# Rebalancing the pipelined conv kernel: DVE takes the first difference planes, Pool issues part of the window DMAs, the gate/finish steps move later, and the last window gets its own buffer

A Trainium2 kernel in raw Bass, reviewed for correctness before it was run.

## The reference

~~~python
import numpy as np
import jax
import jax.numpy as jnp
def _softmax(x, axis=-1):
    return jax.nn.softmax(x, axis=axis)
def _gelu(x):
    return jax.nn.gelu(x, approximate=True)
def _silu(x):
    return jax.nn.silu(x)
def _sigmoid(x):
    return jax.nn.sigmoid(x)
def _layernorm(x, axis=-1, eps=1e-05):
    m = jnp.mean(x, axis=axis, keepdims=True)
    v = jnp.var(x, axis=axis, keepdims=True)
    return (x - m) / jnp.sqrt(v + eps)
def _scatter_add(tgt, idx, src, axis=0):
    return tgt.at[idx].add(src)
def _segment_sum(src, seg, n):
    return jax.ops.segment_sum(src, seg, n)
kernel_name = 'mk_conv_seq_d2_conv_nchw32_r4_3a845d'
def setup_inputs(seed: int=0):
    np.random.seed(seed)
    _w = jnp.asarray
    def _rec_inputs():
        import jax
        import jax.numpy as jnp
        _gk = jax.random.key(seed)
        x = 7.22e-05 + 1 * jax.random.normal(jax.random.fold_in(_gk, 1), (16, 32, 32, 32), jnp.float32)
        return x
    x = _rec_inputs()
    def _L0_conv_setup():
        import jax, jax.numpy as jnp
        import numpy as np
        B, C, H, W = (16, 32, 32, 32)
        K = 8
        HP, WP = (H // K, W // K)
        P = HP * WP
        key = jax.random.key(seed)
        k1, k2 = jax.random.split(key)
        x = jax.random.normal(k1, (B, C, H, W), dtype=jnp.float32)
        g_weight = jax.random.normal(k2, (C * P, C * P), dtype=jnp.float32) * (1.0 / np.sqrt(C * P))
        return {'x': x, 'g_weight': g_weight}
    _L0_conv_all = _L0_conv_setup()
    _L0_conv_in = {k: v for k, v in _L0_conv_all.items() if k in ('g_weight',)}
    del _L0_conv_all
    def _L1_conv_setup():
        import jax, jax.numpy as jnp
        import numpy as np
        from jax import lax
        SHIFTS = (1, 3)
        DN = ('NCHW', 'OIHW', 'NCHW')
        def _diff_kernels(C):
            w1 = np.array([[[-1, 0, 0], [0, 1, 0], [0, 0, 0]], [[0, -1, 0], [0, 1, 0], [0, 0, 0]], [[0, 0, -1], [0, 1, 0], [0, 0, 0]], [[0, 0, 0], [-1, 1, 0], [0, 0, 0]]], dtype=np.float32)
            w1 = w1.reshape(4, 1, 3, 3)
            w2 = w1[:, :, ::-1, ::-1].copy()
            k1 = jnp.asarray(np.tile(w1, (C, 1, 1, 1)))
            k2 = jnp.asarray(np.tile(w2, (C, 1, 1, 1)))
            return (k1, k2)
        def _dwconv(x, w, dilation, groups):
            return lax.conv_general_dilated(x, w, window_strides=(1, 1), padding='SAME', rhs_dilation=(dilation, dilation), feature_group_count=groups, dimension_numbers=DN)
        def _spatial_attention(cen):
            B, C, H, W = cen.shape
            k1, k2 = _diff_kernels(C)
            outs = []
            for shift in SHIFTS:
                o1 = _dwconv(cen, k1, shift, C)
                o2 = _dwconv(cen, k2, shift, C)
                prod = (o1 * o2).reshape(B, C, 4, H, W)
                outs.append(jnp.min(prod, axis=2))
            out = jnp.stack(outs, axis=-1)
            return jnp.max(out, axis=-1) + jnp.mean(out, axis=-1)
        key = jax.random.key(seed)
        k1, k2, k3 = jax.random.split(key, 3)
        B, C, H, W = (8, 32, 64, 64)
        cen = jax.random.normal(k1, (B, C, H, W), dtype=jnp.float32)
        mask = jnp.ones((B, 1, H, W), dtype=jnp.float32)
        dw_weight = jax.random.normal(k2, (C, 1, 3, 3), dtype=jnp.float32) * 0.1
        pw_weight = jax.random.normal(k3, (C, C, 1, 1), dtype=jnp.float32) * 0.1
        return {'cen': cen, 'mask': mask, 'dw_weight': dw_weight, 'pw_weight': pw_weight}
    _L1_conv_all = _L1_conv_setup()
    _L1_conv_in = {k: v for k, v in _L1_conv_all.items() if k in ('mask', 'dw_weight', 'pw_weight')}
    del _L1_conv_all
    return {'x': x, 'L0_conv_g_weight': _L0_conv_in['g_weight'], 'L1_conv_mask': _L1_conv_in['mask'], 'L1_conv_dw_weight': _L1_conv_in['dw_weight'], 'L1_conv_pw_weight': _L1_conv_in['pw_weight']}
def reference(x, L0_conv_g_weight, L1_conv_mask, L1_conv_dw_weight, L1_conv_pw_weight):
    import jax
    import jax.numpy as jnp
    def _L0_conv_ref(x, g_weight):
        import jax, jax.numpy as jnp
        import numpy as np
        B, C, H, W = (16, 32, 32, 32)
        K = 8
        HP, WP = (H // K, W // K)
        P = HP * WP
        n, c, Hh, Ww = x.shape
        k = K
        hp, wp = (Hh // k, Ww // k)
        p = hp * wp
        residual = x
        xp = x.reshape(n, c, hp, k, wp, k).transpose(0, 1, 2, 4, 3, 5)
        xf = xp.reshape(n, c * p, k, k)
        out = jnp.einsum('oi,nikj->nokj', g_weight, xf)
        out = out.reshape(n, c, hp, wp, k, k).transpose(0, 1, 2, 4, 3, 5).reshape(n, c, Hh, Ww)
        return out + residual
    def _L1_conv_ref(cen, mask, dw_weight, pw_weight):
        import jax, jax.numpy as jnp
        import numpy as np
        from jax import lax
        SHIFTS = (1, 3)
        DN = ('NCHW', 'OIHW', 'NCHW')
        def _diff_kernels(C):
            w1 = np.array([[[-1, 0, 0], [0, 1, 0], [0, 0, 0]], [[0, -1, 0], [0, 1, 0], [0, 0, 0]], [[0, 0, -1], [0, 1, 0], [0, 0, 0]], [[0, 0, 0], [-1, 1, 0], [0, 0, 0]]], dtype=np.float32)
            w1 = w1.reshape(4, 1, 3, 3)
            w2 = w1[:, :, ::-1, ::-1].copy()
            k1 = jnp.asarray(np.tile(w1, (C, 1, 1, 1)))
            k2 = jnp.asarray(np.tile(w2, (C, 1, 1, 1)))
            return (k1, k2)
        def _dwconv(x, w, dilation, groups):
            return lax.conv_general_dilated(x, w, window_strides=(1, 1), padding='SAME', rhs_dilation=(dilation, dilation), feature_group_count=groups, dimension_numbers=DN)
        def _spatial_attention(cen):
            B, C, H, W = cen.shape
            k1, k2 = _diff_kernels(C)
            outs = []
            for shift in SHIFTS:
                o1 = _dwconv(cen, k1, shift, C)
                o2 = _dwconv(cen, k2, shift, C)
                prod = (o1 * o2).reshape(B, C, 4, H, W)
                outs.append(jnp.min(prod, axis=2))
            out = jnp.stack(outs, axis=-1)
            return jnp.max(out, axis=-1) + jnp.mean(out, axis=-1)
        C = cen.shape[1]
        out = lax.stop_gradient(_spatial_attention(cen))
        g = _dwconv(out, dw_weight, 1, C)
        g = lax.conv_general_dilated(g, pw_weight, (1, 1), 'SAME', dimension_numbers=DN)
        out_mask = jax.nn.sigmoid(g)
        return cen * out_mask + cen
    def _gn(v, G=16, eps=1e-05):
        B_, C_, H_, W_ = v.shape
        g = v.reshape(B_, G, C_ // G, H_, W_)
        m = jnp.mean(g, axis=(2, 3, 4), keepdims=True)
        s = jnp.var(g, axis=(2, 3, 4), keepdims=True)
        return ((g - m) / jnp.sqrt(s + eps)).reshape(v.shape)
    def _ln_c(v, eps=1e-06):
        m = jnp.mean(v, axis=1, keepdims=True)
        s = jnp.var(v, axis=1, keepdims=True)
        return (v - m) / jnp.sqrt(s + eps)
    def _ln_t(v, eps=1e-05):
        m = jnp.mean(v, axis=-1, keepdims=True)
        s = jnp.var(v, axis=-1, keepdims=True)
        return (v - m) / jnp.sqrt(s + eps)
    def _to_tokens(v):
        B_, C_, H_, W_ = v.shape
        return v.reshape(B_, C_, H_ * W_).transpose(0, 2, 1)
    def _from_tokens(t, like):
        B_, C_, H_, W_ = like.shape
        return t.transpose(0, 2, 1).reshape(B_, C_, H_, W_)
    x = _L0_conv_ref(x, L0_conv_g_weight)
    x = _L1_conv_ref(x, L1_conv_mask, L1_conv_dw_weight, L1_conv_pw_weight)
    return x
_drawn_inputs = setup_inputs
def setup_inputs(seed=0):
    import zlib
    import numpy as np
    out = dict(_drawn_inputs(seed))
    spreads = {}
    factors = {}
    for name, (base, spread) in spreads.items():
        noise = np.random.default_rng([zlib.crc32(name.encode()), seed]).standard_normal(out[name].shape)
        drawn = base * np.exp(spread * noise) if base else spread * noise
        out[name] = jnp.asarray(drawn.astype(out[name].dtype))
    for name, factor in factors.items():
        out[name] = (out[name] * factor).astype(out[name].dtype)
    return out
~~~

## The kernel before

This version passed the check below.

~~~python
import concourse.bass as bass
from concourse import mybir
from contextlib import ExitStack
def build(nc, x, g_weight, dw_weight, pw_weight, out):
    f32 = mybir.dt.float32
    ALU = mybir.AluOpType
    ACT = mybir.ActivationFunctionType
    N, C, H, W = x.shape
    QUADS = 4
    P = QUADS * C
    G = N // QUADS
    K = 8
    HP, WP = H // K, W // K
    BANK = 512
    PAD = 3
    CW = W + 2 * PAD
    AW = W + 2
    TAPS = 3
    SHIFTS = (1, 3)
    DIRS = ((1, 1), (1, 0), (1, -1), (0, 1))
    ND = len(DIRS)
    PLANES = [(s * dy, s * dx) for s in SHIFTS for dy, dx in DIRS]
    NP = len(PLANES)
    SLOT = (0, 1, 2, 0, 1, 1, 0, 2)
    SLOTS = 3
    T = HP + 1
    S_ROWS = [(max(0, K * t - PAD), min(H, K * (t + 1) - PAD)) for t in range(T)]
    V_ROWS = [(max(0, K * t - PAD - 1), min(H, K * (t + 1) - PAD - 1)) for t in range(T)]
    V_ROWS[T - 1] = (V_ROWS[T - 1][0], H)
    gw_v = g_weight.rearrange("(o w) i -> o (w i)", w=WP)
    x_v = x.rearrange("n c (h k) x -> (c h) n (k x)", h=HP)
    dw_v = dw_weight.rearrange("c one i j -> c i (one j)")
    pw_v = pw_weight.rearrange("o c a b -> o (c a b)")
    out_v = out.rearrange("(g q) c y x -> (q c) g (y x)", q=QUADS)
    with ExitStack() as ctx:
        def sb(name, shape):
            return ctx.enter_context(nc.sbuf_tensor(name, shape, f32))
        def sem(name):
            return ctx.enter_context(nc.semaphore(name))
        early = sb("early", [P, N * K * W + 2 * WP * C * HP * WP])
        x_sb = early[:, 0:N * K * W].rearrange("p (n f) -> p n f", n=N)
        w_at = N * K * W
        w_sb = early[:, w_at:w_at + WP * C * HP * WP].rearrange("p (m i k) -> p m k i", m=WP, k=WP)
        wt_at = w_at + WP * C * HP * WP
        wT = early[:, wt_at:wt_at + WP * WP * P].rearrange("p (k m o) -> p k m o", k=WP, m=WP)
        wT_h = early[:, wt_at:wt_at + WP * WP * P].rearrange("p (k m c h) -> p k m h c", k=WP, m=WP, h=HP)
        window = early[0:TAPS * C, 0:QUADS * G * K * AW].rearrange("p (q g f) -> p q g f", q=QUADS, g=G)
        stage = [early[:, wt_at + i * G * K * W:wt_at + (i + 1) * G * K * W] for i in range(2)]
        cen = sb("cen", [P, G, H + 2 * PAD, CW])
        att = sb("att", [P, G, H + 2, AW])
        u = [sb(f"u{j}", [P, G, (H if dy else K) + dy, W + abs(dx)]) for j, (dy, dx) in enumerate(PLANES)]
        m1 = sb("m1", [P, G * K * W])
        m3 = sb("m3", [P, G * K * W])
        eye = sb("eye", [P, (2 * WP - 1) * P])
        pw_sb = sb("pw_sb", [C, TAPS, C])
        dw_sb = sb("dw_sb", [TAPS * C, TAPS])
        wc = sb("wc", [TAPS * C, TAPS, C])
        slots = ctx.enter_context(nc.psum_tensor("slots", [P, SLOTS * 2 * BANK], f32))
        acc = ctx.enter_context(nc.psum_tensor("acc", [P, 2 * BANK], f32))
        w_loaded = sem("w_loaded")
        x_loaded = sem("x_loaded")
        taps_loaded = sem("taps_loaded")
        window_loaded = sem("window_loaded")
        stored = [sem("stored_0"), sem("stored_1")]
        eye_zeroed = sem("eye_zeroed")
        eye_ready = sem("eye_ready")
        cen_padded = sem("cen_padded")
        att_padded = sem("att_padded")
        w_turned = sem("w_turned")
        wT_ready = sem("wT_ready")
        pw_repeated = sem("pw_repeated")
        pw_turned = sem("pw_turned")
        wc_ready = sem("wc_ready")
        mixed = sem("mixed")
        cen_ready = sem("cen_ready")
        u_ready = sem("u_ready")
        u_copied = sem("u_copied")
        multiplied = sem("multiplied")
        compared = sem("compared")
        weighed = sem("weighed")
        att_ready = sem("att_ready")
        convolved = sem("convolved")
        sigmoid_ready = sem("sigmoid_ready")
        gate_ready = sem("gate_ready")
        gated = sem("gated")
        def rows(t):
            return S_ROWS[t][1] - S_ROWS[t][0]
        def u_new(j, t):
            dy = PLANES[j][0]
            r0, r1 = S_ROWS[t]
            return (r0 + (dy if t else 0), r1 + dy)
        def u_rows(j, r0, r1, col, t):
            base = 0 if PLANES[j][0] else S_ROWS[t][0]
            return u[j][:, :, r0 - base:r1 - base, col:col + W]
        def here(j, t):
            return u_rows(j, *S_ROWS[t], max(0, -PLANES[j][1]), t)
        def ahead(j, t):
            dy, dx = PLANES[j]
            r0, r1 = S_ROWS[t]
            return u_rows(j, r0 + dy, r1 + dy, max(0, dx), t)
        def packed(ap, n_rows):
            return ap[:, 0:G * n_rows * W].rearrange("p (g y x) -> p g y x", g=G, x=W)
        def slot(j, t):
            return slots[:, SLOT[j] * 2 * BANK:SLOT[j] * 2 * BANK + G * rows(t) * W]
        def slot_px(j, t):
            return slot(j, t).rearrange("p (g y x) -> p g y x", g=G, x=W)
        def n_compared(j, t):
            return NP * t - 2 * t + (ND - 1) * (j // ND) + j % ND
        def wait_slot(eng, j, t):
            before = [i for i in range(j) if SLOT[i] == SLOT[j]]
            if not before and t == 0:
                eng.wait_ge(wc_ready, 1)
                return
            i, t = (before[-1], t) if before else (max(i for i in range(NP) if SLOT[i] == SLOT[j]), t - 1)
            if i == NP - 1:
                eng.wait_ge(att_ready, t + 1)
            elif i % ND == 0:
                eng.wait_ge(multiplied, NP * t + i + 1)
            else:
                eng.wait_ge(compared, n_compared(i, t))
        block = ctx.enter_context(nc.Block())
        @block.sync
        def _(sp):
            sp.dma_start(early[:, w_at:wt_at], gw_v).then_inc(w_loaded, 16)
            sp.dma_start(x_sb, x_v).then_inc(x_loaded, 16)
            sp.dma_start(pw_sb[:, 0, :], pw_v).then_inc(taps_loaded, 16)
            for i in range(TAPS):
                sp.dma_start(dw_sb[C * i:C * (i + 1), :], dw_v[:, i, :]).then_inc(taps_loaded, 16)
            def store(t):
                r0, r1 = V_ROWS[t]
                sp.wait_ge(gated, t + 1)
                sp.dma_start(out_v[:, :, r0 * W:r1 * W],
                             stage[t % 2][:, 0:G * (r1 - r0) * W].rearrange("p (g f) -> p g f", g=G)
                             ).then_inc(stored[t % 2], 16)
            sp.wait_ge(att_padded, 1)
            sp.wait_ge(mixed, 2 * HP)
            for t in range(T):
                if t >= 1:
                    store(t - 1)
                    sp.wait_ge(convolved, t)
                sp.wait_ge(att_ready, t + 1)
                r0, r1 = V_ROWS[t]
                for i in range(TAPS):
                    for q in range(QUADS):
                        sp.dma_start(
                            window[C * i:C * (i + 1), q, :, 0:(r1 - r0) * AW],
                            att[C * q:C * (q + 1), :, r0 + i:r1 + i, :].rearrange("p g y x -> p g (y x)"),
                        ).then_inc(window_loaded, 16)
            store(T - 1)
            sp.wait_ge(stored[0], 16 * ((T + 1) // 2))
            sp.wait_ge(stored[1], 16 * (T // 2))
        @block.gpsimd
        def _(pool):
            nc.gpsimd.memset(eye[:], 0.0).then_inc(eye_zeroed, 1)
            pool.wait_ge(eye_zeroed, 1)
            mid = eye[:, (WP - 1) * P:WP * P]
            nc.gpsimd.affine_select(out=mid, in_=mid, compare_op=ALU.not_equal, fill=1.0, base=0,
                                    pattern=[[-1, P]], channel_multiplier=1).then_inc(eye_ready, 1)
            for edge in (att[:, :, 0, :], att[:, :, H + 1, :], att[:, :, 1:H + 1, 0], att[:, :, 1:H + 1, W + 1]):
                last = nc.gpsimd.memset(edge, 0.0)
            last.then_inc(att_padded, 1)
            pool.wait_ge(cen_padded, 1)
            for t in range(T):
                pool.wait_ge(cen_ready, min(2 * HP, 2 * (t + 1)))
                for j, (dy, dx) in enumerate(PLANES):
                    r0, r1 = u_new(j, t)
                    left = min(0, dx)
                    wide = W + abs(dx)
                    if dy == 0 and t >= 1:
                        pool.wait_ge(multiplied, NP * (t - 1) + j + 1)
                    base = 0 if dy else S_ROWS[t][0]
                    nc.gpsimd.tensor_tensor(
                        u[j][:, :, r0 - base:r1 - base, :],
                        cen[:, :, PAD + r0:PAD + r1, PAD + left:PAD + left + wide],
                        cen[:, :, PAD + r0 - dy:PAD + r1 - dy, PAD + left - dx:PAD + left - dx + wide],
                        ALU.subtract).then_inc(u_ready, 1)
        @block.scalar
        def _(act):
            def move_mixed(half):
                h = half // 2
                if half == 0:
                    act.wait_ge(cen_padded, 1)
                act.wait_ge(mixed, half + 1)
                for w in (2 * (half % 2), 2 * (half % 2) + 1):
                    last = nc.scalar.activation(
                        cen[:, :, PAD + K * h:PAD + K * (h + 1), PAD + K * w:PAD + K * (w + 1)],
                        acc[:, w * G * K * K:(w + 1) * G * K * K].rearrange("p (g y x) -> p g y x", g=G, x=K),
                        ACT.Copy)
                last.then_inc(cen_ready, 1)
            def copy_ahead(j, t):
                act.wait_ge(u_ready, NP * t + j + 1)
                wait_slot(act, j, t)
                nc.scalar.activation(slot_px(j, t), ahead(j, t), ACT.Copy).then_inc(u_copied, 1)
            def gate(t):
                n = G * (V_ROWS[t][1] - V_ROWS[t][0]) * W
                act.wait_ge(convolved, t + 1)
                nc.scalar.activation(acc[:, 0:n], acc[:, 0:n], ACT.Sigmoid).then_inc(sigmoid_ready, 1)
                act.wait_ge(sigmoid_ready, t + 1)
                nc.scalar.activation(acc[:, 0:n], acc[:, 0:n], ACT.Copy, bias=1.0).then_inc(gate_ready, 1)
            between = {0: {3: 2, 5: 3}, 1: {1: 4, 3: 5, 5: 6, 6: 7}}
            move_mixed(0)
            move_mixed(1)
            for t in range(T):
                for j in range(NP):
                    copy_ahead(j, t)
                    if j in between.get(t, {}):
                        move_mixed(between[t][j])
                if 1 <= t < T - 1:
                    gate(t - 1)
            gate(T - 2)
            gate(T - 1)
        @block.vector
        def _(dve):
            for edge in (cen[:, :, 0:PAD, :], cen[:, :, PAD + H:, :],
                         cen[:, :, PAD:PAD + H, 0:PAD], cen[:, :, PAD:PAD + H, PAD + W:]):
                last = nc.vector.memset(edge, 0.0)
            last.then_inc(cen_padded, 1)
            dve.wait_ge(eye_ready, 1)
            for k in range(WP):
                dve.wait_ge(w_turned, k + 1)
                nc.vector.tensor_tensor(
                    wT[:, k].rearrange("p m o -> p (m o)"), slots[:, k * BANK:(k + 1) * BANK],
                    eye[:, (WP - 1 - k) * P:(2 * WP - 1 - k) * P], ALU.add).then_inc(wT_ready, 1)
            dve.wait_ge(taps_loaded, 16 * (1 + TAPS))
            for i in range(1, TAPS):
                nc.vector.tensor_copy(pw_sb[:, i, :], pw_sb[:, 0, :]).then_inc(pw_repeated, 1)
            dve.wait_ge(pw_turned, 1)
            for i in range(TAPS):
                last = nc.vector.tensor_scalar(wc[:, i, :], slots[0:TAPS * C, 4 * BANK:4 * BANK + C],
                                               dw_sb[:, i:i + 1], -0.5, ALU.mult, ALU.mult)
            last.then_inc(wc_ready, 1)
            def multiply(j, t):
                dve.wait_ge(u_copied, NP * t + j + 1)
                if j % ND == 0:
                    m = (m1, m3)[j // ND]
                    nc.vector.tensor_tensor(packed(m, rows(t)), slot_px(j, t), here(j, t),
                                            ALU.mult).then_inc(multiplied, 1)
                else:
                    nc.vector.tensor_tensor(slot_px(j, t), slot_px(j, t), here(j, t),
                                            ALU.mult).then_inc(multiplied, 1)
            def compare(j, t, done):
                n = G * rows(t) * W
                m = (m1, m3)[j // ND]
                dve.wait_ge(multiplied, done)
                if j % ND > 1:
                    dve.wait_ge(compared, n_compared(j, t) - 1)
                dst = slot(j, t) if j == NP - 1 else m[:, 0:n]
                nc.vector.tensor_tensor(dst, slot(j, t), m[:, 0:n], ALU.max).then_inc(compared, 1)
            def finish(t):
                r0, r1 = V_ROWS[t]
                dve.wait_ge(gate_ready, t + 1)
                if t >= 2:
                    dve.wait_ge(stored[t % 2], 16 * (t // 2))
                nc.vector.tensor_tensor(packed(stage[t % 2], r1 - r0), packed(acc, r1 - r0),
                                        cen[:, :, PAD + r0:PAD + r1, PAD:PAD + W],
                                        ALU.mult).then_inc(gated, 1)
            for t in range(T):
                for what, j in (("m", 0), ("m", 1), ("m", 2), ("x", 1), ("m", 3), ("x", 2), ("m", 4), ("x", 3),
                                ("m", 5), ("m", 6), ("x", 5), ("m", 7), ("x", 6), ("x", 7)):
                    if what == "m":
                        multiply(j, t)
                    else:
                        compare(j, t, NP * t + j + 1)
                n = G * rows(t) * W
                dve.wait_ge(compared, n_compared(NP - 1, t))
                nc.vector.scalar_tensor_tensor(m3[:, 0:n], m1[:, 0:n], 3.0, slot(NP - 1, t), ALU.mult,
                                               ALU.add).then_inc(weighed, 1)
                nc.vector.scalar_tensor_tensor(slot(NP - 1, t), slot(NP - 1, t), 3.0, m1[:, 0:n], ALU.mult,
                                               ALU.add).then_inc(weighed, 1)
                if 1 <= t < T - 1:
                    finish(t - 1)
                r0, r1 = S_ROWS[t]
                dve.wait_ge(weighed, 2 * (t + 1))
                nc.vector.tensor_tensor(att[:, :, 1 + r0:1 + r1, 1:1 + W], slot_px(NP - 1, t),
                                        packed(m3, rows(t)), ALU.min).then_inc(att_ready, 1)
            finish(T - 2)
            finish(T - 1)
        @block.tensor
        def _(pe):
            pe.wait_ge(eye_ready, 1)
            pe.wait_ge(w_loaded, 16)
            ident = eye[:, (WP - 1) * P:WP * P]
            for k in range(WP):
                for m in range(WP):
                    at = (k * WP + m) * P
                    last = nc.tensor.transpose(slots[:, at:at + P], w_sb[:, m, k], ident)
                last.then_inc(w_turned, 1)
            pe.wait_ge(pw_repeated, TAPS - 1)
            nc.tensor.transpose(slots[0:TAPS * C, 4 * BANK:4 * BANK + C],
                                pw_sb[:].rearrange("p i c -> p (i c)"), ident[0:C, 0:C]).then_inc(pw_turned, 1)
            pe.wait_ge(wT_ready, WP)
            pe.wait_ge(x_loaded, 16)
            x_q = early[:, 0:N * K * W].rearrange("p (g q k w j) -> p q w g k j", g=G, q=QUADS, k=K, w=WP)
            for h in range(HP):
                for w in range(WP):
                    half = 2 * h + w // 2
                    if w % 2 == 0 and half >= 2:
                        pe.wait_ge(cen_ready, half - 1)
                    for k in range(WP):
                        for q in range(QUADS):
                            last = nc.tensor.matmul(
                                acc[C * q:C * (q + 1), w * G * K * K:(w + 1) * G * K * K],
                                wT_h[:, k, w, h], x_q[:, q, k],
                                start=k == 0, stop=k == WP - 1)
                    if w % 2:
                        last.then_inc(mixed, 1)
            pe.wait_ge(wc_ready, 1)
            pe.wait_ge(cen_ready, 2 * HP)
            for t in range(T):
                n_rows = V_ROWS[t][1] - V_ROWS[t][0]
                n_img = BANK // (n_rows * W)
                if t >= 1:
                    pe.wait_ge(gated, t)
                pe.wait_ge(window_loaded, 16 * TAPS * QUADS * (t + 1))
                for b in range(G // n_img):
                    for i in range(TAPS):
                        for q in range(QUADS):
                            src = window[:, q, b * n_img:(b + 1) * n_img, 0:n_rows * AW].rearrange(
                                "p g (y x) -> p g y x", x=AW)[:, :, :, i:i + W]
                            last = nc.tensor.matmul(acc[C * q:C * (q + 1), b * BANK:(b + 1) * BANK],
                                                    wc[:, i, :], src, start=i == 0, stop=i == TAPS - 1)
                last.then_inc(convolved, 1)
_INS = ['x', 'L0_conv_g_weight', 'L1_conv_dw_weight', 'L1_conv_pw_weight']
_OUTS = [((16, 32, 32, 32), 'float32')]
def kernel(**inputs):
    import numpy as _np
    import concourse.bacc as _bacc
    from concourse import mybir as _mybir
    from concourse.bass_utils import run_bass_kernel_spmd as _run
    nc = _bacc.Bacc("TRN2", target_bir_lowering=False, num_devices=1)
    arrays, args = {}, []
    for name in _INS:
        a = _np.ascontiguousarray(inputs[name])
        arrays[f"in_{name}_dram"] = a
        args.append(nc.dram_tensor(f"in_{name}_dram", a.shape, _mybir.dt.from_np(a.dtype), kind="ExternalInput").ap())
    for i, (shape, dtype) in enumerate(_OUTS):
        dt = _mybir.dt.from_np(_np.dtype(dtype))
        args.append(nc.dram_tensor(f"out_{i}_dram", shape, dt, kind="ExternalOutput").ap())
    build(nc, *args)
    r = _run(nc, [arrays], core_ids=[0])
    return r.results[0]["out_0_dram"]
~~~

## The change

The change shortens the critical path of the banded attention and convolution pipeline. DVE computes the first two difference planes of band 0 while Pool starts on the others, and the ACT moves of mixed data are issued earlier. Gate and finish for a band now run two bands later, in the middle of the loop body, so that neither engine stalls on the convolution. The last two bands' window DMAs are split between SP and Pool, and the last window has its own columns of `early`, so its load need not wait for the previous convolution.

~~~diff
--- before.py
+++ after.py
@@ -23,8 +23,10 @@
     NP = len(PLANES)
     SLOT = (0, 1, 2, 0, 1, 1, 0, 2)
     SLOTS = 3
     T = HP + 1
+    POOL_FROM = T - 2
+    DVE_PLANES = 2
     S_ROWS = [(max(0, K * t - PAD), min(H, K * (t + 1) - PAD)) for t in range(T)]
     V_ROWS = [(max(0, K * t - PAD - 1), min(H, K * (t + 1) - PAD - 1)) for t in range(T)]
     V_ROWS[T - 1] = (V_ROWS[T - 1][0], H)
     gw_v = g_weight.rearrange("(o w) i -> o (w i)", w=WP)
@@ -36,17 +38,21 @@
         def sb(name, shape):
             return ctx.enter_context(nc.sbuf_tensor(name, shape, f32))
         def sem(name):
             return ctx.enter_context(nc.semaphore(name))
-        early = sb("early", [P, N * K * W + 2 * WP * C * HP * WP])
+        in_window = [QUADS * G * (v1 - v0) * AW for v0, v1 in V_ROWS]
+        window_at = [0] * (T - 1) + [max(in_window)]
+        stage_at = max(window_at[-1] + in_window[-1], N * K * W + WP * C * HP * WP)
+        early = sb("early", [P, stage_at + 2 * G * K * W])
         x_sb = early[:, 0:N * K * W].rearrange("p (n f) -> p n f", n=N)
         w_at = N * K * W
         w_sb = early[:, w_at:w_at + WP * C * HP * WP].rearrange("p (m i k) -> p m k i", m=WP, k=WP)
         wt_at = w_at + WP * C * HP * WP
         wT = early[:, wt_at:wt_at + WP * WP * P].rearrange("p (k m o) -> p k m o", k=WP, m=WP)
         wT_h = early[:, wt_at:wt_at + WP * WP * P].rearrange("p (k m c h) -> p k m h c", k=WP, m=WP, h=HP)
-        window = early[0:TAPS * C, 0:QUADS * G * K * AW].rearrange("p (q g f) -> p q g f", q=QUADS, g=G)
-        stage = [early[:, wt_at + i * G * K * W:wt_at + (i + 1) * G * K * W] for i in range(2)]
+        window = [early[0:TAPS * C, at:at + n].rearrange("p (q g f) -> p q g f", q=QUADS, g=G)
+                  for at, n in zip(window_at, in_window)]
+        stage = [early[:, stage_at + i * G * K * W:stage_at + (i + 1) * G * K * W] for i in range(2)]
         cen = sb("cen", [P, G, H + 2 * PAD, CW])
         att = sb("att", [P, G, H + 2, AW])
         u = [sb(f"u{j}", [P, G, (H if dy else K) + dy, W + abs(dx)]) for j, (dy, dx) in enumerate(PLANES)]
         m1 = sb("m1", [P, G * K * W])
@@ -59,9 +65,10 @@
         acc = ctx.enter_context(nc.psum_tensor("acc", [P, 2 * BANK], f32))
         w_loaded = sem("w_loaded")
         x_loaded = sem("x_loaded")
         taps_loaded = sem("taps_loaded")
-        window_loaded = sem("window_loaded")
+        window_loaded = [sem("window_loaded"), sem("last_window_loaded")]
+        window_loaded_pool = [sem("window_loaded_pool"), sem("last_window_loaded_pool")]
         stored = [sem("stored_0"), sem("stored_1")]
         eye_zeroed = sem("eye_zeroed")
         eye_ready = sem("eye_ready")
         cen_padded = sem("cen_padded")
@@ -73,8 +80,9 @@
         wc_ready = sem("wc_ready")
         mixed = sem("mixed")
         cen_ready = sem("cen_ready")
         u_ready = sem("u_ready")
+        u_ready_dve = sem("u_ready_dve")
         u_copied = sem("u_copied")
         multiplied = sem("multiplied")
         compared = sem("compared")
         weighed = sem("weighed")
@@ -91,8 +99,17 @@
             return (r0 + (dy if t else 0), r1 + dy)
         def u_rows(j, r0, r1, col, t):
             base = 0 if PLANES[j][0] else S_ROWS[t][0]
             return u[j][:, :, r0 - base:r1 - base, col:col + W]
+        def subtract(eng, j, t):
+            dy, dx = PLANES[j]
+            r0, r1 = u_new(j, t)
+            left, wide = PAD + min(0, dx), W + abs(dx)
+            base = 0 if dy else S_ROWS[t][0]
+            return eng.tensor_tensor(
+                u[j][:, :, r0 - base:r1 - base, :],
+                cen[:, :, PAD + r0:PAD + r1, left:left + wide],
+                cen[:, :, PAD + r0 - dy:PAD + r1 - dy, left - dx:left - dx + wide], ALU.subtract)
         def here(j, t):
             return u_rows(j, *S_ROWS[t], max(0, -PLANES[j][1]), t)
         def ahead(j, t):
             dy, dx = PLANES[j]
@@ -117,8 +134,16 @@
             elif i % ND == 0:
                 eng.wait_ge(multiplied, NP * t + i + 1)
             else:
                 eng.wait_ge(compared, n_compared(i, t))
+        def shift(eng, t, quads, sems):
+            r0, r1 = V_ROWS[t]
+            for q in quads:
+                for i in range(TAPS):
+                    eng.dma_start(
+                        window[t][C * i:C * (i + 1), q],
+                        att[C * q:C * (q + 1), :, r0 + i:r1 + i, :].rearrange("p g y x -> p g (y x)"),
+                    ).then_inc(sems[t == T - 1], 16)
         block = ctx.enter_context(nc.Block())
         @block.sync
         def _(sp):
             sp.dma_start(early[:, w_at:wt_at], gw_v).then_inc(w_loaded, 16)
@@ -134,19 +159,14 @@
                              ).then_inc(stored[t % 2], 16)
             sp.wait_ge(att_padded, 1)
             sp.wait_ge(mixed, 2 * HP)
             for t in range(T):
+                if 1 <= t < T - 1:
+                    sp.wait_ge(convolved, t)
+                sp.wait_ge(att_ready, t + 1)
+                shift(sp, t, range(QUADS if t < POOL_FROM else QUADS // 2), window_loaded)
                 if t >= 1:
                     store(t - 1)
-                    sp.wait_ge(convolved, t)
-                sp.wait_ge(att_ready, t + 1)
-                r0, r1 = V_ROWS[t]
-                for i in range(TAPS):
-                    for q in range(QUADS):
-                        sp.dma_start(
-                            window[C * i:C * (i + 1), q, :, 0:(r1 - r0) * AW],
-                            att[C * q:C * (q + 1), :, r0 + i:r1 + i, :].rearrange("p g y x -> p g (y x)"),
-                        ).then_inc(window_loaded, 16)
             store(T - 1)
             sp.wait_ge(stored[0], 16 * ((T + 1) // 2))
             sp.wait_ge(stored[1], 16 * (T // 2))
         @block.gpsimd
@@ -161,20 +181,16 @@
             last.then_inc(att_padded, 1)
             pool.wait_ge(cen_padded, 1)
             for t in range(T):
                 pool.wait_ge(cen_ready, min(2 * HP, 2 * (t + 1)))
-                for j, (dy, dx) in enumerate(PLANES):
-                    r0, r1 = u_new(j, t)
-                    left = min(0, dx)
-                    wide = W + abs(dx)
-                    if dy == 0 and t >= 1:
+                for j in range(DVE_PLANES if t == 0 else 0, NP):
+                    if PLANES[j][0] == 0 and t >= 1:
                         pool.wait_ge(multiplied, NP * (t - 1) + j + 1)
-                    base = 0 if dy else S_ROWS[t][0]
-                    nc.gpsimd.tensor_tensor(
-                        u[j][:, :, r0 - base:r1 - base, :],
-                        cen[:, :, PAD + r0:PAD + r1, PAD + left:PAD + left + wide],
-                        cen[:, :, PAD + r0 - dy:PAD + r1 - dy, PAD + left - dx:PAD + left - dx + wide],
-                        ALU.subtract).then_inc(u_ready, 1)
+                    subtract(nc.gpsimd, j, t).then_inc(u_ready, 1)
+            for t in range(POOL_FROM, T):
+                pool.wait_ge(att_ready, t + 1)
+                pool.wait_ge(convolved, min(t, T - 2))
+                shift(pool, t, range(QUADS // 2, QUADS), window_loaded_pool)
         @block.scalar
         def _(act):
             def move_mixed(half):
                 h = half // 2
@@ -187,27 +203,30 @@
                         acc[:, w * G * K * K:(w + 1) * G * K * K].rearrange("p (g y x) -> p g y x", g=G, x=K),
                         ACT.Copy)
                 last.then_inc(cen_ready, 1)
             def copy_ahead(j, t):
-                act.wait_ge(u_ready, NP * t + j + 1)
+                if t == 0 and j < DVE_PLANES:
+                    act.wait_ge(u_ready_dve, j + 1)
+                else:
+                    act.wait_ge(u_ready, NP * t + j + 1 - DVE_PLANES)
                 wait_slot(act, j, t)
                 nc.scalar.activation(slot_px(j, t), ahead(j, t), ACT.Copy).then_inc(u_copied, 1)
             def gate(t):
                 n = G * (V_ROWS[t][1] - V_ROWS[t][0]) * W
                 act.wait_ge(convolved, t + 1)
                 nc.scalar.activation(acc[:, 0:n], acc[:, 0:n], ACT.Sigmoid).then_inc(sigmoid_ready, 1)
                 act.wait_ge(sigmoid_ready, t + 1)
                 nc.scalar.activation(acc[:, 0:n], acc[:, 0:n], ACT.Copy, bias=1.0).then_inc(gate_ready, 1)
-            between = {0: {3: 2, 5: 3}, 1: {1: 4, 3: 5, 5: 6, 6: 7}}
+            between = {(0, 1): 2, (0, 3): 3, (0, 6): 4, (0, 7): 5, (1, 1): 6, (1, 4): 7}
             move_mixed(0)
             move_mixed(1)
             for t in range(T):
                 for j in range(NP):
                     copy_ahead(j, t)
-                    if j in between.get(t, {}):
-                        move_mixed(between[t][j])
-                if 1 <= t < T - 1:
-                    gate(t - 1)
+                    if (t, j) in between:
+                        move_mixed(between[t, j])
+                    if j == ND - 1 and t >= 2:
+                        gate(t - 2)
             gate(T - 2)
             gate(T - 1)
         @block.vector
         def _(dve):
@@ -253,23 +272,26 @@
                     dve.wait_ge(stored[t % 2], 16 * (t // 2))
                 nc.vector.tensor_tensor(packed(stage[t % 2], r1 - r0), packed(acc, r1 - r0),
                                         cen[:, :, PAD + r0:PAD + r1, PAD:PAD + W],
                                         ALU.mult).then_inc(gated, 1)
+            dve.wait_ge(cen_ready, 2)
+            for j in range(DVE_PLANES):
+                subtract(nc.vector, j, 0).then_inc(u_ready_dve, 1)
             for t in range(T):
                 for what, j in (("m", 0), ("m", 1), ("m", 2), ("x", 1), ("m", 3), ("x", 2), ("m", 4), ("x", 3),
                                 ("m", 5), ("m", 6), ("x", 5), ("m", 7), ("x", 6), ("x", 7)):
                     if what == "m":
                         multiply(j, t)
                     else:
                         compare(j, t, NP * t + j + 1)
+                    if (what, j) == ("x", 2) and t >= 2:
+                        finish(t - 2)
                 n = G * rows(t) * W
                 dve.wait_ge(compared, n_compared(NP - 1, t))
                 nc.vector.scalar_tensor_tensor(m3[:, 0:n], m1[:, 0:n], 3.0, slot(NP - 1, t), ALU.mult,
                                                ALU.add).then_inc(weighed, 1)
                 nc.vector.scalar_tensor_tensor(slot(NP - 1, t), slot(NP - 1, t), 3.0, m1[:, 0:n], ALU.mult,
                                                ALU.add).then_inc(weighed, 1)
-                if 1 <= t < T - 1:
-                    finish(t - 1)
                 r0, r1 = S_ROWS[t]
                 dve.wait_ge(weighed, 2 * (t + 1))
                 nc.vector.tensor_tensor(att[:, :, 1 + r0:1 + r1, 1:1 + W], slot_px(NP - 1, t),
                                         packed(m3, rows(t)), ALU.min).then_inc(att_ready, 1)
@@ -310,13 +332,19 @@
                 n_rows = V_ROWS[t][1] - V_ROWS[t][0]
                 n_img = BANK // (n_rows * W)
                 if t >= 1:
                     pe.wait_ge(gated, t)
-                pe.wait_ge(window_loaded, 16 * TAPS * QUADS * (t + 1))
+                last_t = t == T - 1
+                first = T - 1 if last_t else 0
+                shared = max(0, t + 1 - max(first, POOL_FROM))
+                pe.wait_ge(window_loaded[last_t],
+                           16 * TAPS * (QUADS * (t + 1 - first - shared) + QUADS // 2 * shared))
+                if shared:
+                    pe.wait_ge(window_loaded_pool[last_t], 16 * TAPS * (QUADS // 2) * shared)
                 for b in range(G // n_img):
                     for i in range(TAPS):
                         for q in range(QUADS):
-                            src = window[:, q, b * n_img:(b + 1) * n_img, 0:n_rows * AW].rearrange(
+                            src = window[t][:, q, b * n_img:(b + 1) * n_img].rearrange(
                                 "p g (y x) -> p g y x", x=AW)[:, :, :, i:i + W]
                             last = nc.tensor.matmul(acc[C * q:C * (q + 1), b * BANK:(b + 1) * BANK],
                                                     wc[:, i, :], src, start=i == 0, stop=i == TAPS - 1)
                 last.then_inc(convolved, 1)
~~~

## The check

The check is the build for the chip, then a run in the instruction-level simulator with its race detector on. The run must end, and the outputs must be finite and agree with the reference within bounds. The ways it can end:

A. it passes
B. a data race: two accesses to the same memory (SBUF, PSUM or DRAM) that nothing orders, a PSUM bank conflict among them
C. a semaphore race: a wait that different increments can meet, or an increment or clear that is not ordered with a wait and can change what the wait sees
D. deadlock or hang: instructions wait on each other for ever, whether the build finds the cycle, the simulator stops, or the run times out
E. NaN or inf turns up in an output or on the way
F. wrong values: finite, but they differ from the reference by more than the check allows
G. a read of memory that was never written or still holds another tile's data, or an access out of bounds
H. the build refuses the kernel: no space, an operand or instruction that the hardware rules do not allow, or a check of the builder such as low-precision accumulation
I. the chip stops the program with an error

## The review, before the run

Constants: T=5, G=4, S rows 5/8/8/8/3, V rows 4/8/8/8/4, POOL_FROM=3.

**`early` overlays (least trust).**
- `in_window` is 2176, 4352, 4352, 4352, 2176, so windows 0–3 occupy [0,4352) and window 4 occupies [4352,6528).
- `stage_at` is max(6528, 6144)=6528. The stages are [6528,7552) and [7552,8576), and the allocation is 8576. wT is [6144,8192), inside it.
- Window 4 covers parts of `w_sb` and `wT`. SP is ordered behind their last reads by `sp.wait_ge(mixed, 2 * HP)`, and Pool by `convolved` ≥ 3. It touches no stage and no other window.
- SBUF totals about 206,000 bytes per partition, 1,536 more than before and under about 208 KiB.

**Window reuse.** SP waits `convolved` ≥ t for t=1..3 before overwriting the shared region. Pool waits `min(t, T - 2)`=3 for t=3, which frees window 2. At t=4 the buffer is fresh, so 3 suffices. SP and Pool write different `q` blocks.

**Pool DMA reading `att`.** Interior rows are covered by `pool.wait_ge(att_ready, t + 1)`. The borders come from Pool's own memsets, with no direct wait. The chain `att_padded` → SP → window DMA → PE → `convolved` → Pool orders them. Later DVE writes start at att row r1+2, while the loads end at r1+1.

**DMA semaphore counts.**
- `window_loaded[0]` receives 12, 12, 12 and 6 DMAs. PE waits for 192, 384, 576 and 48·(12+2)=672, all exact.
- `window_loaded[1]` and both Pool semaphores receive 6 DMAs each, and PE waits for 96.
- Increments for the next trip on `window_loaded[0]` follow `convolved`, which follows PE's wait, so no partial count is ambiguous. Band 4, which skips that wait, has its own semaphores.
- `stored` is waited at 16 for finish(2) and finish(3), at 32 for finish(4), and at 48/32 at the end. Each later store follows the matching `gated`.

**Planes on DVE.**
- Pool makes 6 planes at t=0, so its count at (t,j), t≥1, is 8t+j−1. This equals `NP * t + j + 1 - DVE_PLANES`. At t=0, j=2 maps to 1, correct.
- DVE reads `cen` after `cen_ready` ≥ 2, and ACT had waited `cen_padded`, so the pads are ordered too.
- DVE's read of its own u rows in `multiply` goes through `u_ready_dve` → ACT → `u_copied`.
- DVE writes rows 0–5 of u0 and u1. Pool starts at row 6 at t=1.

**Moves.** The `between` order is 2, 3, 4, 5, 6, 7. PE half h needs `cen_ready` h−1, so move 4 at (0,6) needs move 2 at (0,1). Pool's t=1, 2 and 3 need 4, 6 and 8, reached at (0,3), (0,7) and (1,4), each before the copies that need them. Concurrent moves write `cen` rows beyond those the current band reads.

**Deadlock.**
- Both gate and finish run 0, 1, 2 at t=2, 3, 4, then 3 and 4.
- DVE t=2 finish(0) needs gate(0), which ACT runs after its j=3 copy. That needs `convolved` 1, from window 0 alone.
- finish(2) at DVE t=4 needs `convolved` 3, which uses only SP windows. Pool finishing every subtract before its shifts therefore closes no cycle. Its t=4 subtracts need only DVE t=3.
- SP's store(t−1) after shift(t) waits for `gated` t, which DVE reaches in band t+1 for t=1..3, and at the end for 4 and 5. No SP step those finishes need comes later.
- finish(4) needs store(2), already issued.

**PSUM.** `acc` is handed PE → ACT → DVE → PE by `convolved`, `gate_ready` and `gated`. Slot waits are unchanged. finish in mid-loop touches only `acc`, `cen` and `stage`.

**Shapes and numerics.** `window[t]` has f equal to n_rows·34, so the shorter PE slices and the DMA shapes agree. Every window element read is loaded. The DVE subtract has three free dims and fp32 SBUF operands on one start partition. The arithmetic is unchanged.

Chances: A 87%, B 5%, C 2%, D 2%, E 0.5%, F 1%, G 1%, H 1%, I 0.5%.

Forecast: A.

## The result

The version passed the check.

## An earlier try

An earlier version of this change failed with a semaphore race:

~~~text
SemaphoreRace: SP (I-116) increments semaphore 103:window_loaded from 672 to 688 and is not ordered after PE (I-952)'s wait for it >= 672, which can be met by SP (I-107) (incremented it to 592), SP (I-108) (incremented it to 608), SP (I-109) (incremented it to 624), SP (I-110) (incremented it to 640), SP (I-111) (incremented it to 656), SP (I-112) (incremented it to 672) and also by SP (I-108) (incremented it to 608), SP (I-109) (incremented it to 624), SP (I-110) (incremented it to 640), SP (I-111) (incremented it to 656), SP (I-112) (incremented it to 672) and this update: on hardware the wait may pass after either.
~~~

From that version to this one:

~~~diff
--- before.py
+++ after.py
@@ -66,8 +66,8 @@
         w_loaded = sem("w_loaded")
         x_loaded = sem("x_loaded")
         taps_loaded = sem("taps_loaded")
-        window_loaded = sem("window_loaded")
-        window_loaded_pool = sem("window_loaded_pool")
+        window_loaded = [sem("window_loaded"), sem("last_window_loaded")]
+        window_loaded_pool = [sem("window_loaded_pool"), sem("last_window_loaded_pool")]
         stored = [sem("stored_0"), sem("stored_1")]
         eye_zeroed = sem("eye_zeroed")
         eye_ready = sem("eye_ready")
@@ -135,14 +135,14 @@
                 eng.wait_ge(multiplied, NP * t + i + 1)
             else:
                 eng.wait_ge(compared, n_compared(i, t))
-        def shift(eng, t, quads, loaded):
+        def shift(eng, t, quads, sems):
             r0, r1 = V_ROWS[t]
             for q in quads:
                 for i in range(TAPS):
                     eng.dma_start(
                         window[t][C * i:C * (i + 1), q],
                         att[C * q:C * (q + 1), :, r0 + i:r1 + i, :].rearrange("p g y x -> p g (y x)"),
-                    ).then_inc(loaded, 16)
+                    ).then_inc(sems[t == T - 1], 16)
         block = ctx.enter_context(nc.Block())
         @block.sync
         def _(sp):
@@ -333,10 +333,13 @@
                 n_img = BANK // (n_rows * W)
                 if t >= 1:
                     pe.wait_ge(gated, t)
-                late = max(0, t + 1 - POOL_FROM)
-                pe.wait_ge(window_loaded, 16 * TAPS * (QUADS * (t + 1 - late) + QUADS // 2 * late))
-                if late:
-                    pe.wait_ge(window_loaded_pool, 16 * TAPS * (QUADS // 2) * late)
+                last_t = t == T - 1
+                first = T - 1 if last_t else 0
+                shared = max(0, t + 1 - max(first, POOL_FROM))
+                pe.wait_ge(window_loaded[last_t],
+                           16 * TAPS * (QUADS * (t + 1 - first - shared) + QUADS // 2 * shared))
+                if shared:
+                    pe.wait_ge(window_loaded_pool[last_t], 16 * TAPS * (QUADS // 2) * shared)
                 for b in range(G // n_img):
                     for i in range(TAPS):
                         for q in range(QUADS):
~~~

## Which parts matter

Each of these was run through the same check:

- the change without its part at lines 165 to 200 (from `for j, (dy, dx) in enumerate(PLANES):`) of the kernel before: failed with a data race ("RaceCondition: Single-core race (core 0) / WRITE(u0) without proper synchronization with prior op WRITE(u0) which is DVE instruction #14, but this WRITE is only synchronized with DVE instructions through #10. / Prior Instruction I-365 : DVE TensorTensor wait:S[cen_ready]>=2 out=[dt.float32@u0_set:[[4356, 128], [1089, 4], [1, 198]]] in=[dt.float32@cen_set+117:[[5776, 128], [1444, 4], [38, 6], [1, 33]], dt.float32@cen_set+78:[[5776, 128], [1444, 4], [38, 6], [1, 33]]] op=AluOpType.subtract  update:S[u_ready_dve]++1")

## Why

**Window semaphores.** The earlier try decides this place. Bands 0 to 2 bring 12 loads of 16 on SP and band 3 brings 6, so `window_loaded` reaches 192, 384, 576 and 672. The report's increment from 672 to 688 is therefore the first SP load of band 4, and PE's wait for 672 is the one for band 3.

Nothing orders that load behind that wait. SP takes `sp.wait_ge(convolved, t)` only under `if 1 <= t < T - 1:`. The remaining gates are `gated` 3 in store(2) and `att_ready` 5, which DVE reaches with and after finish(2) and so after `convolved` 3. Neither needs PE to have passed its band 3 wait.

The cure is `sems[t == T - 1]`: band 4 counts on its own semaphore, from zero to 96. Bands 0 to 3 may share one, because each next trip's loads follow the `convolved` that comes after PE's wait. In the try the Pool semaphore had the same shape, since `min(t, T - 2)` holds band 4 only to `convolved` 3. The report names only the SP one. Splitting one without the other was not run.

**Who writes u0 and u1 in band 0.** The run with the Pool part left out decides this. With the old loop, Pool also writes plane 0, and the detector reports two unordered writes of u0. DVE's prior write is its instruction #14. Four memsets, four adds, two copies and three `tensor_scalar` make 13, so #14 is the first DVE subtract.

The new `range(DVE_PLANES if t == 0 else 0, NP)` leaves one writer per row. DVE fills rows 0 to 5 (198 = 6 × 33 in the report), and Pool resumes at row 6 in band 1. The part spans several edits, and the run stops at this first report.

**The shifted count.** Pool now makes 38 subtracts, 6 + 4 × 8. `NP * t + j + 1 - DVE_PLANES` ends at 38. Without the subtraction ACT's copy 6 of band 4 would wait for 39 and never go on (not run).

**gate and finish in mid-loop.** In code order, DVE issues m0, m1, m2, x1, m3, x2 and then `finish(t - 2)`, with m4 after it. ACT issues copies 0 to 3 and then `gate(t - 2)`. Copies 0 to 3 need nothing later than that from DVE's same band, so gate can run and finish can follow.

Placing the gate after copy 5 would close a cycle. Copy 5 uses slot 1, whose previous user is plane 4, so it waits for m4. DVE issues m4 only after finish, and finish waits for the gate (not run).

**Overlays in `early`.** Windows 0 to 3 take columns 0 to 4351, window 4 takes 4352 to 6527, and the stages start at 6528. These cover the old x, weights and `wT`. SP's `sp.wait_ge(mixed, 2 * HP)` and Pool's `convolved` wait place the loads after the last mixing matmul. finish writes the stages only after `gate_ready`, which follows a convolution later in PE's order.

Window 4 shares no column with window 3, so its load may overlap the band 3 convolution. Loaded at column 0 with the same waits, it would overwrite window 3 while PE could still read it (not run).

**What is not settled.** The pass says nothing about speed, which is what the change is for. No run isolates the delayed gate and finish, the `between` schedule or the separate last window.

## On a chip

The pass leaves open whether the rebalancing saves time. The Trainium skill's page "SBUF — State Buffer" says a Vector instruction with two SBUF inputs contends with a GpSimd instruction that reads SBUF, and the one that starts second fully blocks, so DVE's new band 0 subtracts and Pool's may block each other instead of overlapping. No hardware run or timing is shown.

## The review in hindsight

The forecast was right, and the deciding step was the one on partial counts: "Band 4, which skips that wait, has its own semaphores." That is what separates this version from the try that failed. The review reached it by asking, for each trip, whether the next loads follow `convolved`, and by finding the one trip that skips it. It also got the ownership of u0 right with "DVE writes rows 0–5 of u0 and u1. Pool starts at row 6 at t=1," and the left-out run confirms DVE's six rows of u0.

One small gap: it placed the stages over part of `wT` by their columns and ordered the last window's loads behind the mixing, but it named no line that orders finish's stage writes after the last `wT` read. `dve.wait_ge(gate_ready, t + 1)` does so through `convolved`.

## What to carry to other kernels

When a load gets its own buffer and drops the wait that held it back, check its completion semaphore as well as its bytes. If the load can start while the earlier trip's loads are still in flight and before the consumer has passed its earlier wait, a shared DMA count can be met by either trip's increments, and an order behind that wait or a semaphore of its own cures it. The Trainium skill's page "DMA: Bandwidth & Descriptors" gives the reason: a later DMA's early engine completions can fill an earlier DMA's count. When work moves from one engine to another, take it out of the old engine's loop, since leaving it in can make two unordered writers, as it did here.
